# Last expert's gather and combine split into column halves, with the second layer norm's statistics and normalisation reworked around it

A Trainium2 kernel in raw Bass for eight cores, reviewed for correctness before it was run.

## The reference

~~~python
import numpy as np
import jax
import jax.numpy as jnp
def _softmax(x, axis=-1):
    return jax.nn.softmax(x, axis=axis)
def _gelu(x):
    return jax.nn.gelu(x, approximate=True)
def _silu(x):
    return jax.nn.silu(x)
def _sigmoid(x):
    return jax.nn.sigmoid(x)
def _layernorm(x, axis=-1, eps=1e-5):
    m = jnp.mean(x, axis=axis, keepdims=True)
    v = jnp.var(x, axis=axis, keepdims=True)
    return (x - m) / jnp.sqrt(v + eps)
def _scatter_add(tgt, idx, src, axis=0):
    return tgt.at[idx].add(src)
def _segment_sum(src, seg, n):
    return jax.ops.segment_sum(src, seg, n)
kernel_name = 'mk_seq_postln_d1_jaxref_2048_784d1f'
def setup_inputs(seed: int = 0):
    np.random.seed(seed)
    _w = jnp.asarray
    def _L0_attn_setup():
        import jax, jax.numpy as jnp
        import numpy as np
        NUM_HEADS = 16
        HEAD_DIM = 128
        key = jax.random.key(seed)
        x = jax.random.normal(key, (2, 2048, 2048), dtype=jnp.float32)
        return {'x': x}
    _L0_attn_in = _L0_attn_setup()
    def _L0_ffn_setup():
        import jax, jax.numpy as jnp
        import numpy as np
        from jax import lax
        H = 2048
        I = 1408
        E = 16
        TOP_K = 6
        IS = 2 * I
        def _swiglu(x, w13_, w2_):
            gu = x @ w13_.T
            g, u = jnp.split(gu, 2, axis=-1)
            return jax.nn.silu(g) * u @ w2_.T
        key = jax.random.key(seed)
        ks = jax.random.split(key, 6)
        return {'hidden_states': jax.random.normal(ks[0], (1, 2048, H), jnp.float32), 'gate_w': jax.random.normal(ks[1], (E, H), jnp.float32) * 0.02, 'w13': jax.random.normal(ks[2], (E, 2 * I, H), jnp.float32) * 0.02, 'w2': jax.random.normal(ks[3], (E, H, I), jnp.float32) * 0.02, 'sw13': jax.random.normal(ks[4], (2 * IS, H), jnp.float32) * 0.02, 'sw2': jax.random.normal(ks[5], (H, IS), jnp.float32) * 0.02}
    _L0_ffn_in = _L0_ffn_setup()
    _d = {
        "L0_attn_x": _L0_attn_in["x"],
        "L0_ffn_gate_w": _L0_ffn_in["gate_w"],
        "L0_ffn_w13": _L0_ffn_in["w13"],
        "L0_ffn_w2": _L0_ffn_in["w2"],
        "L0_ffn_sw13": _L0_ffn_in["sw13"],
        "L0_ffn_sw2": _L0_ffn_in["sw2"],
    }
    _x0 = _d["L0_attn_x"]
    _d["L0_attn_x"] = jax.random.normal(jax.random.fold_in(jax.random.key(seed), 1), (4, 2048, 2048), dtype=_x0.dtype)
    del _x0
    return _d
def reference(L0_attn_x, L0_ffn_gate_w, L0_ffn_w13, L0_ffn_w2, L0_ffn_sw13, L0_ffn_sw2):
    def _L0_attn_ref(x):
        import jax, jax.numpy as jnp
        import numpy as np
        NUM_HEADS = 16
        HEAD_DIM = 128
        B, L, E = x.shape
        H, D = (NUM_HEADS, HEAD_DIM)
        v = x.reshape(B, L, H, D).transpose(0, 2, 1, 3)
        scale = 1.0 / jnp.sqrt(jnp.asarray(D, dtype=x.dtype))
        scores = jnp.einsum('bhqd,bhkd->bhqk', v, v) * scale
        causal = jnp.tril(jnp.ones((L, L), dtype=bool))
        scores = jnp.where(causal[None, None], scores, jnp.asarray(-jnp.inf, dtype=scores.dtype))
        p = jax.nn.softmax(scores, axis=-1)
        y = jnp.einsum('bhqk,bhkd->bhqd', p, v)
        return y.transpose(0, 2, 1, 3).reshape(B, L, E)
    def _L0_ffn_ref(hidden_states, gate_w, w13, w2, sw13, sw2):
        import jax, jax.numpy as jnp
        import numpy as np
        from jax import lax
        H = 2048
        I = 1408
        E = 16
        TOP_K = 6
        IS = 2 * I
        def _swiglu(x, w13_, w2_):
            gu = x @ w13_.T
            g, u = jnp.split(gu, 2, axis=-1)
            return jax.nn.silu(g) * u @ w2_.T
        B, S, Hd = hidden_states.shape
        x = hidden_states.reshape(-1, Hd)
        T = x.shape[0]
        scores = jax.nn.softmax(x @ gate_w.T, axis=-1)
        topk_w, topk_ids = lax.top_k(scores, TOP_K)
        topk_w = topk_w / (topk_w.sum(-1, keepdims=True) + 1e-20)
        combine = jnp.einsum('tk,tke->te', topk_w, jax.nn.one_hot(topk_ids, E, dtype=topk_w.dtype))
        def body(acc, ew):
            w13_e, w2_e, c_e = ew
            y = _swiglu(x, w13_e, w2_e)
            return (acc + c_e[:, None] * y, None)
        out, _ = lax.scan(body, jnp.zeros_like(x), (w13, w2, combine.T))
        out = out + _swiglu(x, sw13, sw2)
        return out.reshape(B, S, Hd)
    x = L0_attn_x
    x = _layernorm(x + _L0_attn_ref(x), axis=-1)
    x = _layernorm(x + _L0_ffn_ref(x, L0_ffn_gate_w, L0_ffn_w13, L0_ffn_w2, L0_ffn_sw13, L0_ffn_sw2), axis=-1)
    return x
~~~

## The kernel before

This version passed the check below.

Parts that the change does not touch are left out, as marked.

~~~python
import numpy as np
import ml_dtypes
import concourse.bass as bass
import concourse.mybir as mybir
from concourse import bacc
from concourse.bass_utils import run_bass_kernel_spmd
F32 = mybir.dt.float32
BF16 = mybir.dt.bfloat16
I32 = mybir.dt.int32
I16 = mybir.dt.int16
U32 = mybir.dt.uint32
U8 = mybir.dt.uint8
AF = mybir.ActivationFunctionType
ALU = mybir.AluOpType
AX = mybir.AxisListType
B = 4
L = 2048
H = 2048
NH = 16
NT = 8
NE = 16
IC = 11
SCALE = 1.0 / float(np.sqrt(128.0))
CBIG = 1.0e30
CAP = 1024
TORD = [0, 4, 1, 5, 2, 6, 3, 7]
N_LIST = [16, 14, 12, 10, 8, 6, 4, 2]
SEQ = [0, 7, 1, 6, 2, 5, 3, 4]
STEPS = 8 * NH
LAG = 6
VW = 130
JORD = [x for i in range(11) for x in (i, 11 + i)]
SJORD = [x for i in range(22) for x in (i, 22 + i)]
def build_program(nc):
    d_xmy = nc.dram_tensor("xmy", [1024, H], F32, kind="ExternalInput").ap()
    d_xv = nc.dram_tensor("xv", [NH, 128, L], F32, kind="ExternalInput").ap()
    d_xk = nc.dram_tensor("xk", [NH, 128, L], F32, kind="ExternalInput").ap()
    d_w13 = nc.dram_tensor("w13t", [NE, 11, 128, 4096], F32, kind="ExternalInput").ap()
    d_sw13 = nc.dram_tensor("sw13t", [22, 128, 4096], F32, kind="ExternalInput").ap()
    d_w2 = nc.dram_tensor("w2t", [NE, 4, 128, IC * 512], F32, kind="ExternalInput").ap()
    d_sw2 = nc.dram_tensor("sw2t", [8, 128, IC * 512], F32, kind="ExternalInput").ap()
    d_gw = nc.dram_tensor("gwt", [16, 128, 16], F32, kind="ExternalInput").ap()
    d_id = nc.dram_tensor("identb", [128, 128], BF16, kind="ExternalInput").ap()
    d_mask = nc.dram_tensor("maskb", [128, 256], BF16, kind="ExternalInput").ap()
    d_one = nc.dram_tensor("onesb", [128, 128], BF16, kind="ExternalInput").ap()
    d_lts = nc.dram_tensor("ltsm", [128, 128], BF16, kind="ExternalInput").ap()
    d_gcon = nc.dram_tensor("gcon", [128, 48], F32, kind="ExternalInput").ap()
    d_tokid = nc.dram_tensor("tokid", [128, 8], I32, kind="ExternalInput").ap()
    d_out = nc.dram_tensor("out", [1024, H], F32, kind="ExternalOutput").ap()
    d_x1 = nc.dram_tensor("x1rows", [1024, H], BF16, kind="Internal").ap()
    d_list = nc.dram_tensor("toklist", [128 * 128, 1], I32, kind="Internal").ap()
    d_ybase = nc.dram_tensor("ybase", [128, NE * 32], F32, kind="ExternalInput").ap()
    d_y = nc.dram_tensor("yrows", [2 * CAP, H], BF16, kind="Internal").ap()
    d_yaddr = nc.dram_tensor("yaddr", [1, NE * 32], I32, kind="Internal").ap()
    y_bytes = d_y.bitcast(U8).rearrange("r c -> (r c)")
    from contextlib import ExitStack
    with ExitStack() as ctx:
        def sb(name, cols, dt):
            return ctx.enter_context(nc.sbuf_tensor(name, [128, cols], dt))
        def sem(name):
            return ctx.enter_context(nc.semaphore(name))
# ... lines 62 to 79 left out
        ps_big = ctx.enter_context(nc.psum_tensor("pb_big", [128, 2048], F32))
        ps_small = ctx.enter_context(nc.psum_tensor("pb_small", [128, 1024], F32))
        pbth = [ctx.enter_context(nc.psum_tensor(f"pbt{i}", [128, 1024], BF16)) for i in "AB"]
# ... lines 83 to 119 left out
        s_xr = [sem(f"s_xr{i}") for i in range(4)]
        s_tr = [sem("s_tr0"), sem("s_tr1")]
        s_trev = [sem("s_trev0"), sem("s_trev1")]
        s_m1g = sem("s_m1g")
        s_m1u = sem("s_m1u")
        s_silu = sem("s_silu")
        s_mul = sem("s_mul")
        s_m2 = sem("s_m2")
        s_m2ev = [sem("s_m2ev0"), sem("s_m2ev1")]
        s_y = [sem(f"s_y{i}") for i in range(8)]
        s_cb = [sem(f"s_cb{i}") for i in range(3)]
        s_cbz = sem("s_cbz")
        s_addr = sem("s_addr")
        s_yz = sem("s_yz")
        s_zero = sem("s_zero")
        s_addrd = sem("s_addrd")
        s_comb = sem("s_comb")
        def ar(off, n):
            return arena[:, off:off + n]
        VB = [xt[:, 2080 * i:2080 * i + 16 * VW] for i in range(3)]
        KTB = [ar(15360 + 2048 * i, 2048) for i in range(2)]
        KIN = [wbufs[i][:].bitcast(F32) for i in range(2)]
        VIN = [wbufs[2 + i][:].bitcast(F32) for i in range(2)]
        IDT, ONE = idb[:], oneb[:]
        def units(i):
            ncols = N_LIST[SEQ[i % 8]] * 128
            return [(0, 1024), (1024, ncols)] if i % 2 == 0 else [(0, ncols)]
        def unit_no(i, u):
            return 3 * (i // 2) + (u if i % 2 == 0 else 2)
        def s_psum(i):
            return ps_big if i % 2 == 0 else ps_small
        def p_buf(i):
            r = i // 2 % 3
            return xt[:, 6240 + 2048 * r:8288 + 2048 * r] if i % 2 == 0 else xt[:, 12384 + 1024 * r:13408 + 1024 * r]
        def pt_buf(i):
            r = i // 2 % 5
            return ar(2048 * r, 2048) if i % 2 == 0 else ar(10240 + 1024 * r, 1024)
        def pt_use(i):
            return 16 * (i // 10 + 1)
        def o_psum(i):
            return pbth[i % 2][:].bitcast(F32)
        def junk(n):
            return ar(16384, H) if n == 0 else ar(0, H)
        XR0, CB0, H0 = 0, 8192, 14336
        GWS = ar(H0 + 11008, 256)
        def scratch(off, cols):
            return ar(H0 + 4096 + 2 * off, 2 * cols).bitcast(F32)
        def st_tile(tt):
            return stream[:, tt * H:(tt + 1) * H]
        def x1r(tt):
            return ar(tt * H, H) if tt < 7 else wsbufs[1][:, 0:H]
        def xrow(t):
            return ar(XR0 + (t % 4) * H, H)
        def yslot(i):
            return ar(CB0 + i * 512, 512)
        def cbuf(t):
            return ar(CB0 + (t % 3) * H, H)
        def hcol(k, half):
            return ar(H0 + k * 1024 + half * 512, 512)
        def m1_no(e, k):
            return 22 + e * 11 + k
        def m2_bank(n):
            return pbs[n % 6][:, 0:512]
        def turn_after(g, i):
            return 3 * g + i if i < 3 and 3 * g + i < 8 else None
        def m2_no(e, g, i):
            return 64 + e * 32 + g * 8 + i
        def xr_use(e, t):
            return 2 * e + t // 4 + 1
        def cb_use(e, t):
            return (8 * e + t) // 3 + 1
        def cslot(e, t):
            return (8 * e + t) % 3
        with nc.Block() as block:
            @block.sync
            def _(E):
                def load_k(h):
                    if h >= 2:
                        E.wait_ge(s_kcast, h - 1)
                    E.dma_start(out=KIN[h % 2], in_=d_xk[h]).then_inc(s_kin[h % 2], 16)
                def load_v(h):
                    if h >= 2:
                        E.wait_ge(s_vcast, h - 1)
                    E.dma_start(out=VIN[h % 2], in_=d_xv[h]).then_inc(s_vin[h % 2], 16)
# ... lines 204 to 207 left out
                for i in range(STEPS):
                    h, idx = divmod(i, 8)
                    ncols = N_LIST[SEQ[idx]] * 128
                    if idx == 2 and h + 2 < NH:
                        load_k(h + 2)
                        load_v(h + 2)
# ... lines 214 to 218 left out
                    if h == 0:
                        tt = SEQ[idx]
                        E.dma_start(out=st_tile(tt), in_=d_xmy[tt * 128:(tt + 1) * 128, :]).then_inc(s_xin[tt], 16)
                E.wait_ge(s_fill, 1)
                E.dma_start(out=d_list.rearrange("(p c) o -> p (c o)", p=128), in_=tlist[:]
# ... lines 224 to 231 left out
                E.wait_ge(s_addr, 1)
                E.dma_start(out=d_yaddr, in_=scratch(1280, 512)[0:1, :].bitcast(I32)).then_inc(s_addrd, 16)
                E.wait_ge(s_zero, 1)
                for a in range(2 * CAP // 128):
                    E.dma_start(out=d_y[a * 128:(a + 1) * 128, :], in_=xrow(3)).then_inc(s_yz, 16)
                E.wait_ge(s_ids, 16 * 48)
                E.dma_start(out=tlist[:], in_=d_list.rearrange("(p c) o -> p (c o)", p=128)
                            ).then_inc(s_list, 16)
                E.wait_ge(s_addrd, 16)
                for e in range(NE):
                    if e > 1:
                        E.wait_ge(s_comb, 8 * (e - 1))
                    for g in range(4):
                        n0 = e * 32 + g * 8
                        regs = [E.alloc_register(f"yaddr{n0 + i}") for i in range(8)]
                        E.load(regs, d_yaddr[0:1, n0:n0 + 8])
                        at = [E.snap(r, donate=True) for r in regs]
                        for i in range(8):
                            n = m2_no(e, g, i)
                            rows = y_bytes[bass.ds(at[i], 128 * 2 * H)].rearrange("(p c) -> p c", p=128)
                            E.wait_ge(s_m2ev[n % 2], n // 2 + 1)
                            E.dma_start(out=rows[:, 0:1024], in_=yslot(i).bitcast(U8),
                                        bounds_check="skip_entire_dma").then_inc(s_y[i], 16)
                        for r in regs:
                            E.free_register(r)
                for idx, tt in enumerate(SEQ):
                    E.wait_ge(s_ln, NT + idx + 1)
                    E.dma_start(out=d_out[tt * 128:(tt + 1) * 128, :], in_=st_tile(tt)
                                ).then_inc(s_out, 16)
                E.wait_ge(s_out, 16 * NT)
            @block.gpsimd
            def _(E):
                def cast_k(h):
                    E.wait_ge(s_kin[h % 2], 16 * (h // 2 + 1))
                    if h >= 2:
                        E.wait_ge(s_qk, 12 * (h - 1))
                    E.tensor_copy(KTB[h % 2], KIN[h % 2]).then_inc(s_kcast, 1)
                def cast_v(h):
                    E.wait_ge(s_vin[h % 2], 16 * (h // 2 + 1))
# ... lines 271 to 274 left out
                def load_w13(j):
                    if j >= 22 + NE * 11:
                        return
                    if j >= 4:
# ... lines 279 to 288 left out
                def fetch_rows(e, t):
                    if e >= NE:
                        return
                    if t >= 4:
                        E.wait_ge(s_tr[1], 8 * e + t - 3)
                    elif e > 0:
                        E.wait_ge(s_tr[1], 8 * e + t - 3)
                    E.indirect_dma_start(
                        out=xrow(t), out_offset=None, in_=d_x1,
                        in_offset=bass.IndirectOffsetOnAxis(
                            ap=tlist[:, e * 8 + t:e * 8 + t + 1].bitcast(U32), axis=0),
                        bounds_check=last_row, oob_is_err=False).then_inc(s_xr[t % 4], 16)
                def fetch_y(e, t):
                    if e < 0:
                        return
                    if t == 0:
                        for i in range(8):
                            E.wait_ge(s_y[i], 16 * 4 * (e + 1))
                    if 8 * e + t >= 3:
                        E.wait_ge(s_comb, 8 * e + t - 2)
                    E.indirect_dma_start(
                        out=ar(CB0 + cslot(e, t) * H, H), out_offset=None, in_=d_y,
                        in_offset=bass.IndirectOffsetOnAxis(
                            ap=cidx[:, t * 16 + e:t * 16 + e + 1].bitcast(U32), axis=0),
                        bounds_check=last_y, oob_is_err=False).then_inc(s_cb[cslot(e, t)], 16)
                last_row, last_y, last_id = (E.alloc_register(n) for n in ("last_row", "last_y", "last_id"))
                E.reg_mov(last_row, 1023)
                E.reg_mov(last_y, 2 * CAP - 1)
                E.reg_mov(last_id, 128 * 128 - 1)
                for h in range(NH):
                    cast_k(h)
                    cast_v(h)
                    if h == 1:
                        E.dma_start(out=GWS.rearrange("p (a b) -> p a b", b=16),
                                    in_=d_gw.rearrange("a p b -> p a b")).then_inc(s_gw, 16)
                E.wait_ge(s_kcast, NH)
                E.wait_ge(s_vcast, NH)
                E.wait_ge(s_pv, STEPS)
                for j in range(2):
                    load_w13(j)
                E.wait_ge(s_xt, 16 * NT)
                for j in range(2, 4):
                    load_w13(j)
                load_w2(0)
                for j in range(11):
                    load_w13(j + 4)
                    if j == 5:
                        E.wait_ge(s_x1, 16 * NT)
                        load_w2(1)
                    if j == 2:
                        E.wait_ge(s_idx, 1)
                        E.wait_ge(s_filled, 16)
                    if j >= 3:
                        for n in range(6 * (j - 3), 6 * (j - 2)):
                            tt, r = divmod(n, 6)
                            E.indirect_dma_start(
                                out=d_list, out_offset=bass.IndirectOffsetOnAxis(
                                    ap=ridx[:, n:n + 1].bitcast(U32), axis=0),
                                in_=tokid[:, tt:tt + 1], in_offset=None,
                                bounds_check=last_id, oob_is_err=False).then_inc(s_ids, 16)
                for wj in range(4):
                    load_w2(wj + 2)
                for j in range(11, 22):
                    load_w13(j + 4)
                    if j == 13:
                        E.wait_ge(s_list, 16)
                        E.wait_ge(s_x1, 16 * NT)
                        E.wait_ge(s_yz, 16 * (2 * CAP // 128))
                        for t in range(4):
                            fetch_rows(0, t)
# ... lines 359 to 363 left out
                E.wait_ge(s_cbz, 1)
                for e in range(NE):
                    for k in range(11):
                        load_w13(m1_no(e, k) + 4)
                        if k == 1:
                            for t in range(3):
                                fetch_y(e - 1, t)
                        elif 4 <= k <= 8:
                            fetch_y(e - 1, k - 1)
                        if k in (2, 3, 9, 10):
                            fetch_rows(e + 1, {2: 0, 3: 1, 9: 2, 10: 3}[k])
                    for g in range(4):
                        if g < 2:
                            for t in ((4, 5, 6), (7,))[g]:
                                fetch_rows(e + 1, t)
                        load_w2(8 + e * 4 + g + 2)
                for t in range(8):
                    fetch_y(NE - 1, t)
            @block.tensor
            def _(E):
                def scores(i):
                    h, idx = divmod(i, 8)
                    ncols = N_LIST[SEQ[idx]] * 128
                    for u, (lo, hi) in enumerate(units(i)):
                        n = unit_no(i, u)
                        if n >= 3:
                            E.wait_ge(s_exp, n - 2)
                        last = hi == ncols
                        for c in range(lo, hi, 512):
                            w = min(512, hi - c)
                            ins = E.matmul(s_psum(i)[:, c:c + w], KTB[h % 2][:, ncols - 128:ncols],
                                           KTB[h % 2][:, c:c + w], start=True, stop=not (last and c + w == hi))
                        if last:
                            ins = E.matmul(s_psum(i)[:, ncols - 256:ncols], IDT, maskb[:], start=False, stop=True)
                        ins.then_inc(s_qk, 1)
                def values(i):
                    h, idx = divmod(i, 8)
                    N = N_LIST[SEQ[idx]]
                    E.wait_ge(s_pt[i % 10], pt_use(i))
                    if i >= 2:
                        E.wait_ge(s_pvev, i - 1)
                    for kt in range(N):
                        ins = E.matmul(o_psum(i)[:, 0:129], pt_buf(i)[:, kt * 128:(kt + 1) * 128],
# ... lines 407 to 423 left out
                E.wait_ge(s_gw, 16)
                E.wait_ge(s_xt, 16 * NT)
                for hc in range(16):
                    for tt in range(NT):
# ... lines 428 to 474 left out
                def turn_rows(e, t):
# ... lines 476 to 478 left out
                    for b in range(2):
                        if 8 * e + t > 0:
                            E.wait_ge(s_trev[b], 8 * e + t)
                        for q in range(8):
                            hc = 8 * b + q
                            ins = E.transpose(pbth[b][:, q * 128:(q + 1) * 128],
                                              xrow(t)[:, hc * 128:(hc + 1) * 128], IDT)
                        ins.then_inc(s_tr[b], 1)
                def shared_m2(ihalf):
                    E.wait_ge(s_mul, 11 * (ihalf + 1))
# ... lines 489 to 531 left out
            def _(E):
# ... lines 533 to 541 left out
                def shift(i):
                    dst, first = stv[:, 8 + i % 8:9 + i % 8], stv[:, i % 8:i % 8 + 1]
                    if i % 2 == 0:
                        ins = E.tensor_scalar(dst, first, stv[:, 16 + i % 8:17 + i % 8], SCALE,
                                              op0=ALU.min, op1=ALU.mult)
                    else:
                        ins = E.tensor_scalar(dst, first, SCALE, None, op0=ALU.mult)
                    ins.then_inc(s_max, 1)
                def total(j):
                    E.wait_ge(s_pv, j + 1)
                    E.reciprocal(stv[:, 24 + j % 8:25 + j % 8], o_psum(j)[:, 128:129])
                def add_out(j):
                    h, idx = divmod(j, 8)
                    s = SEQ[idx]
                    if h == 0:
                        E.wait_ge(s_xin[s], 16)
                    dst = stream[:, s * H + h * 128: s * H + (h + 1) * 128]
                    E.scalar_tensor_tensor(out=dst, in0=o_psum(j)[:, 0:128], scalar=stv[:, 24 + j % 8:25 + j % 8],
                                           in1=dst, op0=ALU.mult, op1=ALU.add).then_inc(s_pvev, 1)
                def ln_sum(idx):
                    E.reduce_sum(stv[:, 32 + idx:33 + idx], st_tile(SEQ[idx]), axis=AX.X)
                def ln_stats(n, g):
                    c = 4 * g
                    E.wait_ge(s_sq, NT * n + 4 * (g + 1))
                    E.drain()
                    mean, var, t = stv[:, 48 + c:52 + c], stv[:, 56 + c:60 + c], stv[:, 64 + c:68 + c]
                    rstd, nb = stv[:, 72 + c:76 + c], stv[:, 80 + c:84 + c]
                    E.tensor_scalar(mean, stv[:, 32 + c:36 + c], 1.0 / H, None, op0=ALU.mult)
                    E.tensor_scalar(var, stv[:, 40 + c:44 + c], 1.0 / H, None, op0=ALU.mult)
                    E.drain()
                    E.tensor_mul(t, mean, mean)
                    E.drain()
                    E.tensor_sub(var, var, t)
                    E.drain()
                    E.tensor_scalar(var, var, 1e-5, None, op0=ALU.add)
                    E.drain().then_inc(s_var, 1)
                    E.wait_ge(s_std, 2 * n + g + 1)
                    E.reciprocal(rstd, stv[:, 88 + c:92 + c])
                    E.drain()
                    E.tensor_mul(t, rstd, rstd)
                    E.drain()
                    E.tensor_mul(t, t, var)
                    E.drain()
                    E.tensor_scalar(t, t, -0.5, 1.5, op0=ALU.mult, op1=ALU.add)
                    E.drain()
                    E.tensor_mul(rstd, rstd, t)
                    E.drain()
                    E.scalar_tensor_tensor(out=nb, in0=mean, scalar=-1.0, in1=rstd, op0=ALU.mult, op1=ALU.mult)
                    E.drain()
                for i in range(STEPS + LAG + 1):
                    j = i - LAG - 1
                    if i < STEPS:
                        peak(i)
                    if j >= 0:
                        total(j)
                    E.drain()
                    if i < STEPS:
                        shift(i)
                    if j >= 0:
                        add_out(j)
                    if STEPS - 8 <= j < STEPS - 4:
                        E.drain()
                        ln_sum(j - STEPS + 8)
                for g in range(2):
                    if g == 1:
                        for idx in range(4, 8):
                            ln_sum(idx)
                    ln_stats(0, g)
                    for idx in range(4 * g, 4 * g + 4):
                        tt = SEQ[idx]
                        E.tensor_scalar(x1r(tt), st_tile(tt), stv[:, 48 + idx:49 + idx], stv[:, 72 + idx:73 + idx],
                                        op0=ALU.subtract, op1=ALU.mult).then_inc(s_cast, 1)
                def te(ap):
                    return ap.rearrange("p (t e) -> p t e", e=16)
                def over_e(ap):
                    return ap.unsqueeze(2).to_broadcast([128, 8, 16])
                def over_t(ap):
                    return ap.unsqueeze(1).to_broadcast([128, 8, 16])
                lg, ex, mk, cc = (scratch(128 * i, 128) for i in range(4))
# ... lines 621 to 625 left out
                def choose():
# ... lines 627 to 647 left out
                    E.drain()
                    E.tensor_copy(maskb, mk).then_inc(s_msk, 1)
                    E.tensor_mul(cc, ex, mk)
                    E.reduce_sum(den, te(ex), axis=AX.X)
# ... lines 652 to 662 left out
                def place():
# ... lines 664 to 672 left out
                    E.drain()
                    E.tensor_tensor(nb, pb5[:, 128:144], na, op=ALU.subtract)
                    E.tensor_scalar(nd, na, -1.0, 512.0, op0=ALU.mult, op1=ALU.add)
                    E.tensor_tensor(te(ge), te(pos), over_t(na), op=ALU.is_ge)
                    E.drain()
                    E.tensor_tensor(te(ge), te(ge), over_t(nd), op=ALU.mult)
                    E.drain()
                    E.tensor_add(cp, pos, ge)
                    E.drain()
                    E.tensor_copy(cpi, cp)
                    E.tensor_tensor(te(cp), te(cp), over_t(gcon[:, 16:32]), op=ALU.add)
                    E.tensor_scalar(ge, mk, -32768.0, 32768.0, op0=ALU.mult, op1=ALU.add)
                    E.drain()
                    E.tensor_add(cidx[:], cp, ge)
                    E.tensor_scalar(pos.bitcast(I32), cpi, 127, 7, op0=ALU.bitwise_and,
                                    op1=ALU.logical_shift_left)
                    E.drain()
                    E.tensor_scalar(cpi, cpi, 7, None, op0=ALU.logical_shift_right)
                    E.drain()
                    E.tensor_tensor(cp, pos.bitcast(I32), cpi, op=ALU.add)
                    E.drain()
                    E.tensor_tensor(te(cp), te(cp), over_t(gcon[:, 32:48]), op=ALU.add)
                    E.drain()
                    E.tensor_tensor(
                        prod.rearrange("p (t r e) -> p t r e", t=8, r=6),
                        hot.rearrange("p (t r e) -> p t r e", t=8, r=6),
                        te(cp).unsqueeze(2).to_broadcast([128, 8, 6, 16]), op=ALU.mult)
                    E.drain()
                    E.reduce_sum(pos[:, 0:48], prod.rearrange("p (a e) -> p a e", e=16), axis=AX.X)
                    E.drain()
                    E.tensor_copy(ridx[:], pos[:, 0:48])
                    nview = nreg[:].rearrange("p (e i) -> p i e", i=10)
                    for half, cnt in ((0, na), (1, nb)):
                        E.tensor_scalar(nview[:, half, :], cnt, 1.0, None, op0=ALU.max)
                    for i, t in enumerate(TORD):
                        E.tensor_scalar(ge[:, i * 16:(i + 1) * 16], (na, nb)[t // 4], 128.0 * (t % 4), 511.0,
# ... lines 709 to 726 left out
                def shared_ev(wj):
                    q, hb = divmod(wj, 2)
                    for tt in range(NT):
                        n = wj * 8 + tt
                        c0 = tt * H + (q % 2) * 1024 + hb * 512
                        dst = stream[:, c0:c0 + 512]
                        E.wait_ge(s_m2, n + 1)
                        E.scalar_tensor_tensor(out=dst, in0=m2_bank(n), scalar=1.0, in1=dst,
                                               op0=ALU.mult, op1=ALU.add).then_inc(s_m2ev[n % 2], 1)
                        if wj >= 4 and turn_after(wj - 4, tt) is not None:
                            turned(0, turn_after(wj - 4, tt))
                def turned(e, t):
                    if e >= NE:
                        return
                    E.wait_ge(s_tr[0], 8 * e + t + 1)
                    E.tensor_copy(xt[:].rearrange("p (hc c) -> p hc c", hc=16)[:, 0:8, t * 128:(t + 1) * 128],
                                  pbth[0][:].rearrange("p (a b) -> p a b", a=8)).then_inc(s_trev[0], 1)
                def combine(e, t):
                    if e < 0:
                        return
                    E.wait_ge(s_cb[cslot(e, t)], 16 * cb_use(e, t))
                    E.scalar_tensor_tensor(out=st_tile(t), in0=ar(CB0 + cslot(e, t) * H, H),
                                           scalar=comb[:, t * 16 + e:t * 16 + e + 1], in1=st_tile(t),
                                           op0=ALU.mult, op1=ALU.add).then_inc(s_comb, 1)
                E.wait_ge(s_ln, NT)
                choose()
                mul(0)
                place()
                for j in range(1, 11):
                    if j == 6:
                        E.wait_ge(s_addrd, 16)
                        E.wait_ge(s_x1, 16 * NT)
                        E.memset(xrow(3), 0.0).then_inc(s_zero, 1)
                    mul(j)
                for wj in range(4):
                    shared_ev(wj)
                E.wait_ge(s_x1, 16 * NT)
                E.memset(ar(CB0, 3 * H), 0.0).then_inc(s_cbz, 1)
                for j in range(11, 22):
                    mul(j)
                for wj in range(4, 8):
                    shared_ev(wj)
                E.drain()
                for e in range(NE):
                    for k in range(11):
                        mul(m1_no(e, k))
                        if 3 <= k:
                            combine(e - 1, k - 3)
                    if e > 0:
                        E.wait_ge(s_comb, 8 * e)
                    for g in range(4):
                        for i in range(8):
                            n = m2_no(e, g, i)
                            if n % 2 == 0:
                                E.wait_ge(s_m2, n + 1)
                                if e * 4 + g > 0:
                                    E.wait_ge(s_y[i], 16 * (e * 4 + g))
                                E.tensor_copy(yslot(i), m2_bank(n)).then_inc(s_m2ev[0], 1)
                            if turn_after(g, i) is not None:
                                turned(e + 1, turn_after(g, i))
                for t in range(8):
                    combine(NE - 1, t)
                E.drain()
                for idx in range(8):
                    ln_sum(idx)
                for g in range(2):
                    ln_stats(1, g)
                    for idx in range(4 * g, 4 * g + 4):
                        tt = SEQ[idx]
                        E.tensor_scalar(st_tile(tt), st_tile(tt), stv[:, 48 + idx:49 + idx], stv[:, 72 + idx:73 + idx],
                                        op0=ALU.subtract, op1=ALU.mult).then_inc(s_ln, 1)
            @block.scalar
            def _(E):
                for dst, src in ((IDT, d_id), (maskb[:], d_mask)):
                    E.dma_start(out=dst, in_=src).then_inc(s_const, 16)
                for dst, src in ((ONE, d_one), (ltsb[:], d_lts), (gcon[:], d_gcon), (tokid[:], d_tokid),
                                 (scratch(2440, 512), d_ybase)):
                    E.dma_start(out=dst, in_=src).then_inc(s_constc, 16)
                for i in range(STEPS):
                    E.wait_ge(s_max, i + 1)
                    if i >= 6:
                        E.wait_ge(s_pt[(i - 6) % 10], pt_use(i - 6))
                    for lo, hi in units(i):
                        E.activation(p_buf(i)[:, lo:hi], s_psum(i)[:, lo:hi], AF.Exp,
                                     bias=stv[:, 8 + i % 8:9 + i % 8], scale=SCALE).then_inc(s_exp, 1)
                def ln_squares(n, g):
                    for idx in range(4 * g, 4 * g + 4):
                        tt = SEQ[idx]
                        if n == 0:
                            E.wait_ge(s_pvev, 8 * (NH - 1) + idx + 1)
                        else:
                            E.wait_ge(s_comb, 8 * (NE - 1) + tt + 1)
                        if idx > 0:
                            E.wait_ge(s_sq, NT * n + idx)
                        E.activation(junk(n), st_tile(tt), AF.Square, accum_out=stv[:, 40 + idx:41 + idx]
                                     ).then_inc(s_sq, 1)
                def ln_std(n, g):
                    E.wait_ge(s_var, 2 * n + g + 1)
                    E.activation(stv[:, 88 + 4 * g:92 + 4 * g], stv[:, 56 + 4 * g:60 + 4 * g], AF.Sqrt
                                 ).then_inc(s_std, 1)
                ln_squares(0, 0)
                ln_std(0, 0)
                ln_squares(0, 1)
                ln_std(0, 1)
                for idx, tt in enumerate(SEQ):
                    E.wait_ge(s_cast, idx + 1)
                    E.activation(st_tile(tt), st_tile(tt), AF.Identity, bias=stv[:, 80 + idx:81 + idx],
                                 scale=stv[:, 72 + idx:73 + idx]).then_inc(s_ln, 1)
                E.wait_ge(s_gmx, 1)
                E.activation(scratch(128, 128), scratch(0, 128), AF.Exp).then_inc(s_gexp, 1)
                def silu(j):
                    E.wait_ge(s_m1g, j + 1)
                    if j > 0:
                        E.wait_ge(s_mul, j)
                    for half in range(2):
                        ins = E.activation(sgs[half][:], pbs[half][:, 0:512], AF.Silu)
                    ins.then_inc(s_silu, 1)
                def turned(e, t):
                    if e >= NE:
                        return
                    E.wait_ge(s_tr[1], 8 * e + t + 1)
                    E.activation(xt[:].rearrange("p (hc c) -> p hc c", hc=16)[:, 8:16, t * 128:(t + 1) * 128],
                                 pbth[1][:].rearrange("p (a b) -> p a b", a=8), AF.Copy).then_inc(s_trev[1], 1)
                for j in range(22):
                    silu(j)
                for t in range(8):
                    turned(0, t)
                for e in range(NE):
                    for k in range(11):
                        silu(m1_no(e, k))
                    E.wait_ge(s_cbz, 1)
                    if e > 0:
                        E.wait_ge(s_comb, 8 * e)
                    for g in range(4):
                        for i in range(8):
                            n = m2_no(e, g, i)
                            if n % 2 == 1:
                                E.wait_ge(s_m2, n + 1)
                                if e * 4 + g > 0:
                                    E.wait_ge(s_y[i], 16 * (e * 4 + g))
                                E.activation(yslot(i), m2_bank(n), AF.Copy).then_inc(s_m2ev[1], 1)
                            if turn_after(g, i) is not None:
                                turned(e + 1, turn_after(g, i))
                ln_squares(1, 0)
                ln_std(1, 0)
                ln_squares(1, 1)
                ln_std(1, 1)
    return nc
def _host_prep(L0_ffn_gate_w, L0_ffn_w13, L0_ffn_w2, L0_ffn_sw13, L0_ffn_sw2):
    gw = np.asarray(L0_ffn_gate_w, dtype=np.float32)
    w13 = np.asarray(L0_ffn_w13, dtype=np.float32)
    w2 = np.asarray(L0_ffn_w2, dtype=np.float32)
    sw13 = np.asarray(L0_ffn_sw13, dtype=np.float32)
    sw2 = np.asarray(L0_ffn_sw2, dtype=np.float32)
    w13t = w13.reshape(16, 22, 128, 16, 128).transpose(0, 1, 4, 3, 2).reshape(16, 22, 128, 2048)
    w13t = np.ascontiguousarray(
        w13t[:, JORD].reshape(16, 11, 2, 128, 2048).transpose(0, 1, 3, 2, 4).reshape(16, 11, 128, 4096))
    sw13t = sw13.reshape(44, 128, 16, 128).transpose(0, 3, 2, 1).reshape(44, 128, 2048)
    sw13t = np.ascontiguousarray(
# ... lines 886 to 891 left out
    identb = np.eye(128, dtype=ml_dtypes.bfloat16)
    dd = np.arange(128)[:, None]
    kl = np.arange(128)[None, :]
    onesb = np.ones((128, 128), dtype=ml_dtypes.bfloat16)
# ... lines 896 to 949 left out
~~~

## The change

The change shortens the tail after the last expert. As soon as column groups 0 and 1 of expert 15 are in DRAM, their half rows are gathered and added while groups 2 and 3 are still being evacuated, and the second half follows. The add also produces the row sums through `accum_out`, ScalarE squares each half as it becomes ready, and `ln_stats` adds the two partial sums. The final normalisation is shared: VectorE takes six tiles and ScalarE two.

~~~diff
--- before.py
+++ after.py
@@ -128,8 +128,12 @@
         s_m2ev = [sem("s_m2ev0"), sem("s_m2ev1")]
         s_y = [sem(f"s_y{i}") for i in range(8)]
         s_cb = [sem(f"s_cb{i}") for i in range(3)]
         s_cbz = sem("s_cbz")
+        s_tail = [sem(f"s_tail{i}") for i in range(8)]
+        s_half = [sem(f"s_half{i}") for i in range(2)]
+        s_nb = sem("s_nb")
+        s_lnb = sem("s_lnb")
         s_addr = sem("s_addr")
         s_yz = sem("s_yz")
         s_zero = sem("s_zero")
         s_addrd = sem("s_addrd")
@@ -158,9 +162,9 @@
             return 16 * (i // 10 + 1)
         def o_psum(i):
             return pbth[i % 2][:].bitcast(F32)
         def junk(n):
-            return ar(16384, H) if n == 0 else ar(0, H)
+            return ar(16384, H) if n == 0 else sgs[0][:].bitcast(BF16)
         XR0, CB0, H0 = 0, 8192, 14336
         GWS = ar(H0 + 11008, 256)
         def scratch(off, cols):
             return ar(H0 + 4096 + 2 * off, 2 * cols).bitcast(F32)
@@ -187,8 +191,11 @@
         def xr_use(e, t):
             return 2 * e + t // 4 + 1
         def cb_use(e, t):
             return (8 * e + t) // 3 + 1
+        cidx2 = maskb[:, 0:32].bitcast(I32)
+        def tail_slot(half, t):
+            return ar(XR0 + t * 1024, 1024) if half == 0 else ar(H0 + t * 1024, 1024)
         def cslot(e, t):
             return (8 * e + t) % 3
         with nc.Block() as block:
             @block.sync
@@ -254,9 +261,12 @@
                                         bounds_check="skip_entire_dma").then_inc(s_y[i], 16)
                         for r in regs:
                             E.free_register(r)
                 for idx, tt in enumerate(SEQ):
-                    E.wait_ge(s_ln, NT + idx + 1)
+                    if idx < 6:
+                        E.wait_ge(s_ln, NT + idx + 1)
+                    else:
+                        E.wait_ge(s_lnb, idx - 5)
                     E.dma_start(out=d_out[tt * 128:(tt + 1) * 128, :], in_=st_tile(tt)
                                 ).then_inc(s_out, 16)
                 E.wait_ge(s_out, 16 * NT)
             @block.gpsimd
@@ -376,10 +386,20 @@
                         if g < 2:
                             for t in ((4, 5, 6), (7,))[g]:
                                 fetch_rows(e + 1, t)
                         load_w2(8 + e * 4 + g + 2)
-                for t in range(8):
-                    fetch_y(NE - 1, t)
+                last_y2 = E.alloc_register("last_y2")
+                E.reg_mov(last_y2, 4 * CAP - 1)
+                E.wait_ge(s_tr[1], 8 * NE)
+                for half in range(2):
+                    for i in range(8):
+                        E.wait_ge(s_y[i], 16 * (4 * (NE - 1) + 2 + 2 * half))
+                    for t in SEQ:
+                        E.indirect_dma_start(
+                            out=tail_slot(half, t), out_offset=None, in_=d_y.rearrange("r (h c) -> (r h) c", h=2),
+                            in_offset=bass.IndirectOffsetOnAxis(
+                                ap=cidx2[:, half * 8 + t:half * 8 + t + 1].bitcast(U32), axis=0),
+                            bounds_check=last_y2, oob_is_err=False).then_inc(s_tail[t], 16)
             @block.tensor
             def _(E):
                 def scores(i):
                     h, idx = divmod(i, 8)
@@ -561,10 +581,14 @@
                 def ln_sum(idx):
                     E.reduce_sum(stv[:, 32 + idx:33 + idx], st_tile(SEQ[idx]), axis=AX.X)
                 def ln_stats(n, g):
                     c = 4 * g
-                    E.wait_ge(s_sq, NT * n + 4 * (g + 1))
-                    E.drain()
+                    E.wait_ge(s_sq, NT * (n + n) + 4 * (g + 1))
+                    E.drain()
+                    if n == 1:
+                        for a, b in ((32 + c, c), (40 + c, 8 + c)):
+                            E.tensor_add(stv[:, a:a + 4], stv[:, a:a + 4], stv[:, b:b + 4])
+                        E.drain()
                     mean, var, t = stv[:, 48 + c:52 + c], stv[:, 56 + c:60 + c], stv[:, 64 + c:68 + c]
                     rstd, nb = stv[:, 72 + c:76 + c], stv[:, 80 + c:84 + c]
                     E.tensor_scalar(mean, stv[:, 32 + c:36 + c], 1.0 / H, None, op0=ALU.mult)
                     E.tensor_scalar(var, stv[:, 40 + c:44 + c], 1.0 / H, None, op0=ALU.mult)
@@ -586,9 +610,9 @@
                     E.drain()
                     E.tensor_mul(rstd, rstd, t)
                     E.drain()
                     E.scalar_tensor_tensor(out=nb, in0=mean, scalar=-1.0, in1=rstd, op0=ALU.mult, op1=ALU.mult)
-                    E.drain()
+                    E.drain().then_inc(s_nb, 1)
                 for i in range(STEPS + LAG + 1):
                     j = i - LAG - 1
                     if i < STEPS:
                         peak(i)
@@ -683,8 +707,12 @@
                     E.tensor_tensor(te(cp), te(cp), over_t(gcon[:, 16:32]), op=ALU.add)
                     E.tensor_scalar(ge, mk, -32768.0, 32768.0, op0=ALU.mult, op1=ALU.add)
                     E.drain()
                     E.tensor_add(cidx[:], cp, ge)
+                    E.drain()
+                    for half in range(2):
+                        E.tensor_scalar(cidx2[:, half * 8:half * 8 + 8], te(cidx[:])[:, :, NE - 1], 2, half,
+                                        op0=ALU.mult, op1=ALU.add)
                     E.tensor_scalar(pos.bitcast(I32), cpi, 127, 7, op0=ALU.bitwise_and,
                                     op1=ALU.logical_shift_left)
                     E.drain()
                     E.tensor_scalar(cpi, cpi, 7, None, op0=ALU.logical_shift_right)
@@ -747,8 +775,16 @@
                     E.wait_ge(s_cb[cslot(e, t)], 16 * cb_use(e, t))
                     E.scalar_tensor_tensor(out=st_tile(t), in0=ar(CB0 + cslot(e, t) * H, H),
                                            scalar=comb[:, t * 16 + e:t * 16 + e + 1], in1=st_tile(t),
                                            op0=ALU.mult, op1=ALU.add).then_inc(s_comb, 1)
+                def add_half(half, idx):
+                    t = SEQ[idx]
+                    dst = st_tile(t)[:, half * 1024:half * 1024 + 1024]
+                    E.wait_ge(s_tail[t], 16 * (half + 1))
+                    E.scalar_tensor_tensor(out=dst, in0=tail_slot(half, t),
+                                           scalar=comb[:, t * 16 + NE - 1:t * 16 + NE], in1=dst, op0=ALU.mult,
+                                           op1=ALU.add, accum_out=stv[:, 32 * half + idx:32 * half + idx + 1]
+                                           ).then_inc(s_half[half], 1)
                 E.wait_ge(s_ln, NT)
                 choose()
                 mul(0)
                 place()
@@ -783,19 +819,24 @@
                                     E.wait_ge(s_y[i], 16 * (e * 4 + g))
                                 E.tensor_copy(yslot(i), m2_bank(n)).then_inc(s_m2ev[0], 1)
                             if turn_after(g, i) is not None:
                                 turned(e + 1, turn_after(g, i))
-                for t in range(8):
-                    combine(NE - 1, t)
-                E.drain()
-                for idx in range(8):
-                    ln_sum(idx)
-                for g in range(2):
-                    ln_stats(1, g)
-                    for idx in range(4 * g, 4 * g + 4):
-                        tt = SEQ[idx]
-                        E.tensor_scalar(st_tile(tt), st_tile(tt), stv[:, 48 + idx:49 + idx], stv[:, 72 + idx:73 + idx],
-                                        op0=ALU.subtract, op1=ALU.mult).then_inc(s_ln, 1)
+                            if e == NE - 1 and g == 3:
+                                add_half(0, i)
+                def normal(idx):
+                    tt = SEQ[idx]
+                    E.tensor_scalar(st_tile(tt), st_tile(tt), stv[:, 48 + idx:49 + idx], stv[:, 72 + idx:73 + idx],
+                                    op0=ALU.subtract, op1=ALU.mult).then_inc(s_ln, 1)
+                for idx in range(5):
+                    add_half(1, idx)
+                ln_stats(1, 0)
+                for idx in range(5, 8):
+                    add_half(1, idx)
+                for idx in range(4):
+                    normal(idx)
+                ln_stats(1, 1)
+                for idx in range(4, 6):
+                    normal(idx)
             @block.scalar
             def _(E):
                 for dst, src in ((IDT, d_id), (maskb[:], d_mask)):
                     E.dma_start(out=dst, in_=src).then_inc(s_const, 16)
@@ -808,26 +849,29 @@
                         E.wait_ge(s_pt[(i - 6) % 10], pt_use(i - 6))
                     for lo, hi in units(i):
                         E.activation(p_buf(i)[:, lo:hi], s_psum(i)[:, lo:hi], AF.Exp,
                                      bias=stv[:, 8 + i % 8:9 + i % 8], scale=SCALE).then_inc(s_exp, 1)
-                def ln_squares(n, g):
+                def ln_squares(g):
                     for idx in range(4 * g, 4 * g + 4):
                         tt = SEQ[idx]
-                        if n == 0:
-                            E.wait_ge(s_pvev, 8 * (NH - 1) + idx + 1)
-                        else:
-                            E.wait_ge(s_comb, 8 * (NE - 1) + tt + 1)
+                        E.wait_ge(s_pvev, 8 * (NH - 1) + idx + 1)
                         if idx > 0:
-                            E.wait_ge(s_sq, NT * n + idx)
-                        E.activation(junk(n), st_tile(tt), AF.Square, accum_out=stv[:, 40 + idx:41 + idx]
+                            E.wait_ge(s_sq, idx)
+                        E.activation(junk(0), st_tile(tt), AF.Square, accum_out=stv[:, 40 + idx:41 + idx]
                                      ).then_inc(s_sq, 1)
+                def half_squares(half, idx):
+                    E.wait_ge(s_half[half], idx + 1)
+                    E.wait_ge(s_sq, NT * (1 + half) + idx)
+                    c = 8 + 32 * half + idx
+                    E.activation(junk(1), st_tile(SEQ[idx])[:, half * 1024:half * 1024 + 1024], AF.Square,
+                                 accum_out=stv[:, c:c + 1]).then_inc(s_sq, 1)
                 def ln_std(n, g):
                     E.wait_ge(s_var, 2 * n + g + 1)
                     E.activation(stv[:, 88 + 4 * g:92 + 4 * g], stv[:, 56 + 4 * g:60 + 4 * g], AF.Sqrt
                                  ).then_inc(s_std, 1)
-                ln_squares(0, 0)
+                ln_squares(0)
                 ln_std(0, 0)
-                ln_squares(0, 1)
+                ln_squares(1)
                 ln_std(0, 1)
                 for idx, tt in enumerate(SEQ):
                     E.wait_ge(s_cast, idx + 1)
                     E.activation(st_tile(tt), st_tile(tt), AF.Identity, bias=stv[:, 80 + idx:81 + idx],
@@ -866,12 +910,19 @@
                                     E.wait_ge(s_y[i], 16 * (e * 4 + g))
                                 E.activation(yslot(i), m2_bank(n), AF.Copy).then_inc(s_m2ev[1], 1)
                             if turn_after(g, i) is not None:
                                 turned(e + 1, turn_after(g, i))
-                ln_squares(1, 0)
-                ln_std(1, 0)
-                ln_squares(1, 1)
-                ln_std(1, 1)
+                for idx in range(8):
+                    half_squares(0, idx)
+                for g in range(2):
+                    for idx in range(4 * g, 4 * g + 4):
+                        half_squares(1, idx)
+                    ln_std(1, g)
+                E.wait_ge(s_nb, 4)
+                for idx in range(6, 8):
+                    tt = SEQ[idx]
+                    E.activation(st_tile(tt), st_tile(tt), AF.Identity, bias=stv[:, 80 + idx:81 + idx],
+                                 scale=stv[:, 72 + idx:73 + idx]).then_inc(s_lnb, 1)
     return nc
 def _host_prep(L0_ffn_gate_w, L0_ffn_w13, L0_ffn_w2, L0_ffn_sw13, L0_ffn_sw2):
     gw = np.asarray(L0_ffn_gate_w, dtype=np.float32)
     w13 = np.asarray(L0_ffn_w13, dtype=np.float32)
~~~

## The check

The check is the build for the chip, then a run in the instruction-level simulator with its race detector on. The run must end, and the outputs must be finite and agree with the reference within bounds. The ways it can end:

A. it passes
B. a data race: two accesses to the same memory (SBUF, PSUM or DRAM) that nothing orders, a PSUM bank conflict among them
C. a semaphore race: a wait that different increments can meet, or an increment or clear that is not ordered with a wait and can change what the wait sees
D. deadlock or hang: instructions wait on each other for ever, whether the build finds the cycle, the simulator stops, or the run times out
E. NaN or inf turns up in an output or on the way
F. wrong values: finite, but they differ from the reference by more than the check allows
G. a read of memory that was never written or still holds another tile's data, or an access out of bounds
H. the build refuses the kernel: no space, an operand or instruction that the hardware rules do not allow, or a check of the builder such as low-precision accumulation
I. the chip stops the program with an error

## The review, before the run

**`s_tail`, two gathers per semaphore (least trusted).** Each `s_tail[t]` is raised by 16 for half 0 and by 16 for half 1. VectorE waits with `E.wait_ge(s_tail[t], 16 * (half + 1))`. The wait for 16 is sound only if the half 1 gather of that `t` is ordered after that wait or after the half 0 gather's completion.

GpSimd never waits on `s_tail` or `s_half`. Its only gate for half 1 is `s_y[i] >= 16 * 64` for all i. Those come from the y stores of (15, 3, i), with n = 568 + i:
- Even n is evacuated by VectorE and odd n by ScalarE.
- VectorE's last evacuation is n = 574 (i = 6). In program order it follows `add_half(0, 5)` but precedes `add_half(0, 6)`.
- n = 575 belongs to ScalarE, which waits for no `add_half`.
- Sync then waits for `s_m2ev[0] >= 288` and `s_m2ev[1] >= 288`, and stores.

So the half 1 gathers are ordered after the waits for idx 0 to 5 only. For idx 6 and 7 (`SEQ[6]` = 3, `SEQ[7]` = 4) nothing orders the second gather's increment after the first wait, nor after the first gather's completion. Either gather's increments can meet `s_tail[3] >= 16` and `s_tail[4] >= 16`.

The Trainium skill's page "DMA: Bandwidth & Descriptors" says that DMAs on one queue are not ordered in completion, and asks for one semaphore per in-flight slot. The slots' bytes differ, so the fault lies in the count. In practice half 0 probably lands long before, so values would look right. The older rings `s_xr`, `s_cb` and `s_y` all make the next DMA wait for the previous consumer.

**`d_y`.** The half 0 gather overlaps the stores of groups 2 and 3. View row 2r + h holds columns h·1024 onwards, so half 0 reads groups 0 and 1 only, and bytes are disjoint. A detector that took a gather as reading its whole source would object. In the old code gathers and stores never overlapped.

**`s_y` at 62·16.** Store g + 1 on a slot follows the evacuators' wait for store g, so the increments are chained. Safe.

**`tail_slot(0, ·)`**, arena 0 to 8192, is the `xrow` ring. `s_tr[1] >= 8 * NE` = 128 covers every transpose. `junk(1)` moved away. Safe.

**`tail_slot(1, ·)`** overlays `hcol` k = 0 to 7. All eight final `s_y` counts imply that all m2 matmuls are done. Safe.

**Unselected tokens** keep stale finite bf16 rows, multiplied by a zero weight. Index 2·(cp + 32768) + half exceeds 4095, so it is skipped.

**`cidx2` in `maskb`.** VectorE passed `s_pv >= 128` first, so PE's mask reads are over. A drain separates the `cidx` write from its read, and `s_cbz` orders GpSimd after it. 32 bf16 columns give 16 int32. The vector block's own `maskb` is 128 wide, so apparently another buffer.

**`junk(1)`** needs `sgs[0]` to be 512 fp32, which its declaration should give. `s_sq` orders successive writes.

**Counts.** `s_sq` reaches 8, 16 and 24; `ln_stats(1, g)` waits for 20 and 24. `s_var` and `s_std` reach 4, `s_nb` reaches 4, `s_ln` reaches 14 and `s_lnb` reaches 2. All match their waits.

**Statistics columns.** Sums use 0–7 and 32–39, squares 8–15 and 40–47. The added pairs match, with drains around them.

**Stream tiles.** `combine(14, ·)` is closed by `s_comb >= 120`. The halves are disjoint, and normalisation starts only after the squares that read those tiles. ScalarE's two tiles are covered by `s_half[1]` and `s_nb`.

**Deadlock.** Half 0 needs only stores through group 1, and `ln_stats(1, 0)` needs squares of idx 0–3, whose adds precede it. No cycle.

**Build.** `accum_out` on `scalar_tensor_tensor` and integer immediates with mult/add are the small doubts.

A 0.26, B 0.10, C 0.51, D 0.02, E 0.01, F 0.03, G 0.02, H 0.04, I 0.01

Forecast: C.

## The result

The version failed with a semaphore race.

~~~text
SemaphoreRace: Pool (I-2992) increments semaphore 186:s_tail3 from 16 to 32 and is not ordered after DVE (I-31491)'s wait for it >= 16, which can be met by Pool (I-2976) (incremented it to 16) and also by this update: on hardware the wait may pass after either.
~~~

## The repair

A later version passed the same check. Against the failing version:

~~~diff
--- before.py
+++ after.py
@@ -385,18 +385,20 @@
                     for g in range(4):
                         if g < 2:
                             for t in ((4, 5, 6), (7,))[g]:
                                 fetch_rows(e + 1, t)
                         load_w2(8 + e * 4 + g + 2)
                 last_y2 = E.alloc_register("last_y2")
                 E.reg_mov(last_y2, 4 * CAP - 1)
                 E.wait_ge(s_tr[1], 8 * NE)
                 for half in range(2):
+                    if half == 1:
+                        E.wait_ge(s_half[0], 8)
                     for i in range(8):
                         E.wait_ge(s_y[i], 16 * (4 * (NE - 1) + 2 + 2 * half))
                     for t in SEQ:
                         E.indirect_dma_start(
                             out=tail_slot(half, t), out_offset=None, in_=d_y.rearrange("r (h c) -> (r h) c", h=2),
                             in_offset=bass.IndirectOffsetOnAxis(
                                 ap=cidx2[:, half * 8 + t:half * 8 + t + 1].bitcast(U32), axis=0),
                             bounds_check=last_y2, oob_is_err=False).then_inc(s_tail[t], 16)
             @block.tensor
~~~

## Why

The fault is in GpSimd's new tail loop. Each `s_tail[t]` serves two gathers: both trips of `for half in range(2):` end in `.then_inc(s_tail[t], 16)`. VectorE tells them apart only by count, in `E.wait_ge(s_tail[t], 16 * (half + 1))`. A wait for 16 is unambiguous only if the second gather on that `t` cannot add anything before the wait has passed or the first gather has delivered its full 16.

The only gate between the first trip's gathers and the second's is `E.wait_ge(s_y[i], 16 * (4 * (NE - 1) + 2 + 2 * half))`. With half = 1 this is 16 · 64 for every i. It says that the y stores of expert 15, group 3 have landed. It says nothing directly about any `add_half`.

There is an indirect order, and it covers six of the eight tiles:
- The group 3 blocks are n = 568 + i. VectorE evacuates even n and ScalarE odd n.
- VectorE's last evacuation is i = 6, n = 574. In its program it stands after `add_half(0, 5)` and before `add_half(0, 6)`.
- The sync engine stores that slot once `s_m2ev[0]` reaches 574 // 2 + 1 = 288, and that store raises `s_y[6]`.
- ScalarE's evacuation of n = 575 waits for no `add_half`.

So the second gathers come after the waits of idx 0 to 5, and after nothing that proves the waits of idx 6 or 7 have passed. `SEQ[6]` is 3 and `SEQ[7]` is 4. The message names `s_tail3`, the first tile that the indirect order does not reach.

The instruction numbers agree. After tile 3's first gather come tile 4's gather (1), eight `s_y` waits (8), and the second trip's gathers up to tile 3, which is seventh (7). That is 16, and I-2992 minus I-2976 is 16. I-31491 is the wait of `add_half(0, 6)`. Tile 4 has the same gap by the code; the message reports only tile 3.

The repair adds two lines: `if half == 1:` and `E.wait_ge(s_half[0], 8)`. `s_half[0]` is raised once by each `add_half(0, idx)`, and each add stands behind its own `s_tail[t] >= 16` wait. A count of 8 therefore means that all eight waits have passed, and that all eight first gathers had delivered their full 16. From then on only the second gather can take `s_tail[t]` from 16 to 32.

This is a cure and not a silencing. It adds the missing order between the consumer of one DMA and the issue of the next on the same semaphore. It closes no cycle in the code shown, and the repaired run ended: `add_half(0, ·)` needs the half 0 gathers, which need stores only through group 1, and VectorE's evacuations before it, which need no half 1 gather.

The diff holds nothing else, and the repaired version passed. So the half 0 gather running beside the group 2 and 3 stores into `d_y`, the `accum_out` on `scalar_tensor_tensor`, `cidx2` inside `maskb` and the moved `junk(1)` are all accepted by this check.

A second set of eight semaphores, one per half and tile, should also remove the ambiguity (not run). What the added wait costs in time is not shown. Nor is it shown whether the failing version's values would have been right, because the run ended at the race.

## On a chip

By the code it could do harm. The Trainium skill's page "DMA: Bandwidth & Descriptors" says that SDMA engines finish independently and each add to the semaphore, and reports stale partitions on trn2 when two in-flight DMAs shared one; here `add_half(0, 6)` or `add_half(0, 7)` could read a half-row slot before its first gather had fully landed. How likely this is is not shown, since the second gather is issued only after the group 3 stores have landed and no chip run of this kernel appears.

## The review in hindsight

The review named the fault, the tiles and the letter. The deciding step was to follow the only gate between the two trips, `s_y[i] >= 16 * 64`, back through the sync stores to the evacuations and place them in VectorE's program: n = 574 "follows `add_half(0, 5)` but precedes `add_half(0, 6)`". That gave the exact split between six safe tiles and two exposed ones, and the message named the first exposed tile, `s_tail3`.

Two other observations helped. GpSimd "never waits on `s_tail` or `s_half`", and the kernel's older rings make each new DMA wait for the previous consumer. The repair adds exactly such a wait.

The doubts about the `d_y` overlap and about `accum_out` were reasonable to price. Both constructs are unchanged in the version that passed, so neither was a fault under this check.

## What to carry to other kernels

When two DMAs raise the same semaphore, ask what stops the second from being issued before the wait for the first has passed. A gate on the second DMA's input data need not give that order: trace it back to the consumer and check every trip, because an indirect order may cover most of a loop and miss its last trips. The cure here was a wait by the issuing engine on the consumer's own completion count, every increment of which stands behind a wait for the first DMA. Such a gap opens easily when one transfer is split into two and an old ring's wait on its consumer is dropped.
